# A change to a kernel

A Trainium2 kernel in raw Bass. Each change is traced through the code before it is run; then its result is given, and at the end why.

## The inputs

From the reference program:

~~~python
kernel_name = 'mk_macaron_d1_jaxref_r8_90f93d'
~~~

The reference program's inputs, by name, type and shape:

~~~text
L0_attn_input_sequence: float32 [4, 1024, 128]
L0_attn_Wk: float32 [128, 128]
L0_attn_bk: float32 [128]
L0_attn_gk: float32 [128]
L0_attn_betak: float32 [128]
L0_attn_Wq: float32 [128, 128]
L0_attn_bq: float32 [128]
L0_attn_gq: float32 [128]
L0_attn_betaq: float32 [128]
L0_attn_Wv: float32 [128, 128]
L0_attn_bv: float32 [128]
L0_attn_gv: float32 [128]
L0_attn_betav: float32 [128]
L0_ffn_wqkv: float32 [2, 128, 1536]
L0_ffn_q_scale: float32 [2, 64]
L0_ffn_k_scale: float32 [2, 64]
L0_ffn_wo: float32 [2, 512, 128]
L0_ffn_ln_g: float32 [2, 128]
L0_ffn_ln_b: float32 [2, 128]
L0_ffn_w1: float32 [2, 128, 682]
L0_ffn_b1: float32 [2, 682]
L0_ffn_w2: float32 [2, 341, 128]
L0_ffn_b2: float32 [2, 128]
~~~

## The kernel

This version passes the check below. Parts that the changes do not touch are left out, as marked.

~~~python
from contextlib import ExitStack
import numpy as np
import concourse.bass as bass
from concourse import mybir
ALU = mybir.AluOpType
ACT = mybir.ActivationFunctionType
AX = mybir.AxisListType.X
F32 = mybir.dt.float32
BF16 = mybir.dt.bfloat16
F32R = mybir.dt.float32r
P = 128
DIM = 128
HEADS = 8
DH = 64
WIN = 64
INNER = HEADS * DH
HID = DIM * 4 * 2 // 3
DEPTH = 2
SEQS = 4
SLEN = 1024
TILES = SLEN // P
ITERS = DEPTH * SEQS
NT = ITERS * TILES
PAIRS = HEADS // 2
CH = [(0, 128), (128, 128), (256, HID - 256)]
EPS = 1e-5
QK_SCALE = float(DH) ** 0.5
HALF = TILES // 2
TH, QKV, TQK, ATT, WO, FFN_IN = 1, 2, 4, 5, 6, 7
BURST = TILES + FFN_IN - 1
LAST = (ITERS - 1) * TILES + BURST
KQV, LN_OUT, LN_IN = 0, 3 * TILES, 4 * TILES
SLOTS = 5 * TILES
class Tile:
    def __init__(self, it, c, stack):
        self.it, self.c = it, c
        self.i = c % TILES
        self.first = stack * NT
    def count(self, back=0, every=1, unit=1):
        c = self.c - back + self.first
        k = (c // every + 1) * unit
        return k if self.it is None else self.it * (TILES // every * unit) + k
    def loads(self):
        k = self.c // TILES
        layer = (k if self.it is None else self.it + k) // SEQS
        return layer + (self.first // NT * DEPTH + 1)
def need(eng, sem, count):
    if not isinstance(count, int) or count > 0:
        eng.wait_ge(sem, count)
def pipeline(eng, step, stack):
    def tile_of(it, g):
        def f(skew):
            c = g - skew
            if it is None and not 0 <= c < NT:
                return None
            return Tile(it, c, stack)
        return f
    def burst_of(it, g):
        if (g - BURST) % TILES or (it is None and g < BURST):
            return None
        n = (g - BURST) // TILES + stack * ITERS
        return n if it is None else it + n
    for g in range(TILES):
        step(tile_of(None, g), burst_of(None, g), None)
    with eng.Fori(1, ITERS) as it:
        for j in range(TILES):
            step(tile_of(it, j), burst_of(it, j), burst_of(it, j - 1))
    for g in range(NT, LAST + 2):
        step(tile_of(None, g), burst_of(None, g), burst_of(None, g - 1))
def build(nc, x_in, w_attn, b_attn, kq_gain, v_gain, wqkv, qk_gain, wo_in, ln_gb, w1_in, b1_in, w2_in,
          b2_in, rope_in, mask_in, ident_in, out):
    stream = nc.dram_tensor("stream", [DEPTH + 1, SEQS, SLEN + 1, DIM], F32, kind="Internal").ap()
    rope_d = nc.dram_tensor("rope_d", [DEPTH, P, TILES, 2, 2, DH], F32, kind="Internal").ap()
    qkv_d = nc.dram_tensor("qkv_d", [DEPTH, P, 2, 3 * INNER], F32, kind="Internal").ap()
    w1_d = nc.dram_tensor("w1_d", [DEPTH, P, 2, 2 * HID], F32, kind="Internal").ap()
    mid = nc.dram_tensor("mid", [SEQS, SLEN, DIM], F32, kind="Internal").ap()
    with ExitStack() as ctx:
        def sb(name, shape, dt=F32):
            return ctx.enter_context(nc.sbuf_tensor(name, shape, dt))
        def ps(name, cols):
            return ctx.enter_context(nc.psum_tensor(name, [P, cols], F32))
        def sem(name):
            return ctx.enter_context(nc.semaphore(name))
        def sems(name, n):
            return [sem(f"{name}{k}") for k in range(n)]
# ... lines 86 to 89 left out
        zeros = sb("zeros", [P, DIM])
# ... lines 91 to 93 left out
        w_o = sb("w_o", [P, PAIRS, DIM])
        w_1 = sb("w_1", [P, 2, 2 * HID])
        w_2 = sb("w_2", [P, 3, DIM])
# ... lines 97 to 101 left out
        b_2 = sb("b_2", [P, DIM])
# ... lines 103 to 109 left out
        x_mid = sb("x_mid", [P, TILES, DIM])
        x_b2 = sb("x_b2", [P, TILES, DIM])
        x_new = sb("x_new", [P, TILES, DIM])
# ... lines 113 to 121 left out
        q_r = sb("q_r", [P, 2, INNER])
        k_a = sb("k_a", [P, INNER])
        k_r = sb("k_r", [P, 2, INNER])
# ... lines 125 to 135 left out
        oT = sb("oT", [P, PAIRS, P])
# ... lines 137 to 144 left out
        act2 = sb("act2", [P, 2, 3, HALF * P])
# ... lines 146 to 157 left out
        QK = ps("QK", 1024)
        VB = ps("VB", 512)
        SC = ps("SC", 1024)
        TT = ps("TT", 1024)
        OB = ps("OB", 512)
# ... lines 163 to 172 left out
        s_wow = sem("s_wow")
        s_ffnw = sem("s_ffnw")
# ... lines 175 to 179 left out
        s_hl = sem("s_hl")
# ... lines 181 to 183 left out
        s_sq = sem("s_sq")
# ... lines 185 to 191 left out
        s_rot = sem("s_rot")
        s_qr = sem("s_qr")
        s_ka = sem("s_ka")
        s_kr = sem("s_kr")
        s_tqk = sem("s_tqk")
# ... lines 197 to 202 left out
        s_tp = sem("s_tp")
# ... lines 204 to 209 left out
        s_oT = sem("s_oT")
        s_y = sem("s_y")
        s_xm = sem("s_xm")
        s_xb2 = sem("s_xb2")
# ... lines 214 to 222 left out
        s_w1 = sem("s_w1")
        s_gelu = sem("s_gelu")
        s_act2 = sem("s_act2")
        s_w2 = sem("s_w2")
        s_xn = sem("s_xn")
        s_st = sem("s_st")
        g_in = sems("g_in", SEQS)
        g_fin = sems("g_fin", SEQS)
        g_ld = sem("g_ld")
# ... lines 232 to 277 left out
        def fr(ap):
            return ap.bitcast(F32R)
        def product(mm, dst, left, right):
            for k, (a, b) in enumerate(((0, 0), (0, 1), (1, 0))):
                last = mm(dst, fr(left(a)), fr(right(b)), start=(k == 0), stop=(k == 2))
            return last
        def flat(buf):
            return buf[:].rearrange("p t c -> p (t c)") if len(buf.shape) == 3 else buf[:]
        def tokens(buf):
            return buf[:] if len(buf.shape) == 3 else buf[:].rearrange("p (t c) -> p t c", t=TILES)
        def banks(k):
            src = TT if k % 2 == 0 else QK
            return src[:, 0:512], src[:, 512:1024]
        def qk(ap):
            return ap.rearrange("p (t h d) -> p t h d", t=2, d=DH)
        def rows(ap):
            return ap.rearrange("(t p) c -> p t c", p=P)
        def stack_done(eng, stack):
            eng.wait_ge(s_st, (stack + 1) * ITERS * 32 + 16)
        @block.sync
        def _(sp):
            for s in range(SEQS):
                sp.dma_start(arrived[s][:], rows(x_in[s])).then_inc(g_in[s], 16)
            for dst, src in ((rope_raw, rope_in.rearrange("p t a b d -> p (t a b d)")), (qkv_raw[0], wqkv[0]),
                             (qkv_raw[1], wqkv[1]), (ident[:], ident_in), (mask_f[:], mask_in),
# ... lines 303 to 309 left out
                             (gains[:, :, :, 1, 32:64], qk_gain[:, :, 0:32].partition_broadcast(P))):
                sp.dma_start(dst, src).then_inc(s_w, 16)
            sp.dma_start(b_1raw[:], b1_in).then_inc(s_w, 16)
            sp.wait_ge(s_zero, ZEROED)
            sp.dma_start(stream[:, :, 0, :].rearrange("l s c -> (l s) c"), zeros[0:(DEPTH + 1) * SEQS, :]).then_inc(s_st, 16)
            def store_tables(l):
                for part in range(2):
                    sp.dma_start(rope_d[l, :, part * HALF:part * HALF + HALF].rearrange("p t a b d -> p t (a b d)"),
                                 rope_of[l][part]).then_inc(s_tab, 16)
                    sp.dma_start(qkv_d[l, :, part], qkv_of[l][part]).then_inc(s_tab, 16)
                    sp.dma_start(w1_d[l, :, part], w1_of[l][part]).then_inc(s_tab, 16)
            def load_rope(l, i):
                sp.dma_start(rope[:, i], rope_d[l, :, i]).then_inc(s_rope[i], 16)
            def load_ffn(l, whole=True):
                if whole:
                    sp.dma_start(w_1[:], w1_d[l]).then_inc(s_ffnw, 16)
                sp.dma_start(b_1[:], b_1all[:, l]).then_inc(s_ffnw, 16)
                sp.dma_start(b_2[:], b_2all[:, l]).then_inc(s_ffnw, 16)
                for c, (at, n) in enumerate(CH):
                    sp.dma_start(w_2[0:n, c, :], w2_in[l, at:at + n, :]).then_inc(s_ffnw, 16)
            def load_qkv(l):
                sp.dma_start(w_qkv[:], qkv_d[l]).then_inc(s_qkvw, 16)
            def load_wo(l):
                sp.dma_start(w_o[:], wo_in[l].rearrange("(c p) n -> p c n", p=P)).then_inc(s_wow, 16)
            def loads(t, l, s):
                i, k = t.i, t.i % 4
                base = P * i
                sp.dma_start(x_att[:, i, :], stream[l, s, base + 1:base + 1 + P, :]).then_inc(s_x[i], 16)
                sp.dma_start(h[:, k, 0:64], stream[l, s, base + 1:base + 1 + P, 0:64]).then_inc(s_h[k], 16)
                sp.dma_start(h[:, k, 64:128], stream[l, s, base:base + P, 64:128]).then_inc(s_h[k], 16)
            def moves(tile):
                if t := tile(QKV):
                    a, k = t.i % 2, t.i
                    need(sp, s_vown, t.count())
                    sp.dma_start(v_prev[0:64, k, :], v_own[0:64, k, :]).then_inc(s_vlo[a], 16)
                    sp.dma_start(v_prev[64:128, (k + 1) % TILES, :], v_own[64:128, k, :]).then_inc(s_vup[a], 16)
                if t := tile(WO):
                    i, k = t.i, t.i % 4
                    need(sp, s_xm, t.count())
                    sp.dma_start(h2[:, k, 0:64], x_mid[:, i, 0:64]).then_inc(s_h2[k], 16)
                    sp.dma_start(h2[1:128, k, 64:128], x_mid[0:127, i, 64:128]).then_inc(s_h2[k], 16)
                    before = x_mid[127:128, i - 1, 64:128] if i else zeros[0:1, 0:64]
                    sp.dma_start(h2[0:1, k, 64:128], before).then_inc(s_h2[k], 16)
            def store(l, s, n):
                for half in range(2):
                    need(sp, s_xn, n * 2 + (half + 1))
                    a, b = half * HALF, (half + 1) * HALF
                    sp.dma_start(rows(stream[l + 1, s, 1 + a * P:1 + b * P, :]), x_new[:, a:b, :]).then_inc(s_st, 16)
            def stack(k):
                first = k * ITERS
                def iteration(it, c, l, s, lb, sb_, at=(), after_burst=None):
                    for j in range(TILES):
                        def tile(skew):
                            n = j - skew + c
                            return Tile(it, n, k) if it is not None or 0 <= n < NT else None
                        if l is not None:
                            if not isinstance(l, int) or l > 0:
                                if j == 0:
                                    need(sp, s_st, (first - 1 + (c // TILES if it is None else it)) * 32 + 16)
                            loads(tile(0), l, s)
                        for when, do in at:
                            if when == j:
                                do()
                        moves(tile)
                        if j == BURST - TILES and lb is not None:
                            store(lb, sb_, (c // TILES if it is None else it) - 1 + first)
                            if after_burst:
                                after_burst()
                def wait_tile(s_, n, unit=1):
                    need(sp, s_, (n + k * NT + 1) * unit)
                if k == 0:
# ... lines 381 to 386 left out
                    sp.wait_ge(s_w, N_CONST)
                    sp.wait_ge(s_b1, 1)
                    load_ffn(0, whole=False)
                    sp.wait_ge(g_sto, 16 * SEQS)
                    sp.wait_ge(s_st, 16)
                iteration(None, 0, 0, 0, None, None)
                if k == 0:
                    sp.wait_ge(s_rope[TILES - 1], 1)
                    sp.wait_ge(s_qkvw, 1)
                    sp.wait_ge(s_ffnw, 96 - 15)
                    store_tables(0)
                with sp.Fori(1, SEQS - 1) as it:
                    iteration(it, 0, 0, it, 0, it - 1)
                sp.wait_ge(s_tab, DEPTH * 6 * 16)
                m = (SEQS - 1) * TILES
                def rope_after(i):
                    def do():
                        wait_tile(s_rot, m + i)
                        load_rope(1, i)
                    return do
                iteration(None, m, 0, SEQS - 1, 0, SEQS - 2,
                          [(i + 3, rope_after(i)) for i in range(TILES - 3)])
                def after_qkv():
                    wait_tile(s_v, m + TILES - 1)
                    load_qkv(1)
                def after_wo():
                    wait_tile(s_y, m + TILES - 1)
                    load_wo(1)
                iteration(None, m + TILES, 1, 0, 0, SEQS - 1,
                          [(0, rope_after(5)), (1, rope_after(6)), (2, after_qkv), (2, rope_after(7)), (6, after_wo)],
                          lambda: load_ffn(1))
                with sp.Fori(SEQS + 1, ITERS) as it:
                    iteration(it, 0, 1, it - SEQS, 1, it - SEQS - 1)
                for g in range(NT, LAST + 1):
                    moves(lambda skew: Tile(None, g - skew, k) if 0 <= g - skew < NT else None)
                store(1, SEQS - 1, first + ITERS - 1)
            stack(0)
            stack_done(sp, 0)
            def attention_loads(s):
                sp.dma_start(x_att[:], rows(x_in[s])).then_inc(g_ld, 16)
                sp.dma_start(x_b2[:], rows(stream[DEPTH, s, 1:, :])).then_inc(g_ld, 16)
            def attention(s, more):
                if more:
                    sp.wait_ge(g_x1, s + 1)
                    attention_loads(s + 1)
                sp.wait_ge(g_x2, (s + 1) * TILES)
                sp.dma_start(rows(mid[s]), x_2[:]).then_inc(g_sto, 16)
                sp.wait_ge(g_y, s * 2 + (SEQS + 2))
                sp.dma_start(rows(stream[0, s, 1:, :]), x_new[:]).then_inc(g_sto, 16)
# ... lines 436 to 438 left out
            for i in range(TILES):
                load_rope(0, i)
            load_ffn(0)
            with sp.Fori(0, SEQS - 1) as s:
                attention(s, True)
            attention(SEQS - 1, False)
            sp.wait_ge(g_sto, SEQS * 3 * 16)
# ... lines 446 to 457 left out
        def _(pe):
            mm = nc.tensor.matmul
            def transpose(dst, src):
                return nc.tensor.transpose(dst, src, ident[:])
# ... lines 462 to 471 left out
            def probs_transposed(t, half):
                pe.wait_ge(s_p, t.count(unit=2) + (half - 1))
                for hd in range(4 * half, 4 * half + 4):
                    last = transpose(TT[:, hd * P:hd * P + P], probs[:, t.i % 2, hd, :])
                last.then_inc(s_tp, 1)
            def masked(t, bank):
                m = 1 if t.i == 0 else 0
                mm(SC[:, bank * 512:bank * 512 + 512], ident_b[:],
                   mask_b[:, m:m + 1, :].to_broadcast([P, 4, P]), start=True, stop=False,
                   skip_group_check=True)
# ... lines 482 to 494 left out
                            last = mm(sc[q, e, c, 0:keys.shape[1], :], qT[d, b, c, q], keys,
                                      start=False, stop=True, skip_group_check=True)
                last.then_inc(s_s, 1)
            def step(stack):
                def f(tile, burst, before):
                    if t := tile(TQK):
                        b = t.i % 2
                        pe.wait_ge(s_qr, t.count())
                        pe.wait_ge(s_kr, t.count())
                        if t2 := tile(QKV + 1):
                            pe.wait_ge(s_rot, t2.count())
                            pe.wait_ge(s_sq, t2.count())
                        for m, src in ((1, k_r), (0, q_r)):
                            for c in range(PAIRS):
                                last = transpose(QK[:, m * 512 + c * P:m * 512 + c * P + P], src[:, b, c * P:c * P + P])
                            last.then_inc(s_tqk, 1)
                    if t := tile(ATT):
                        probs_transposed(t, 0)
                    if t := tile(WO):
                        if t.i == 0:
                            pe.wait_ge(s_wow, t.loads() * 16)
                        pe.wait_ge(s_oT, t.count())
                        if before is not None:
                            pe.wait_ge(s_xn, before * 2 + 2)
                        for c in range(PAIRS):
                            last = mm(OB[:, 0:DIM], oT[:, c, :], w_o[:, c, :], start=(c == 0), stop=(c == PAIRS - 1))
                        last.then_inc(s_y, 1)
                    if t := tile(QKV):
                        i, b = t.i, t.i % 2
                        if i == 0:
# ... lines 525 to 532 left out
                        for m, signal in ((0, s_q), (1, s_k)):
                            product(mm, QK[:, m * 512:m * 512 + 512], lambda x: hT[:, b, x, :],
                                    lambda x: w_qkv[:, x, m * 512:m * 512 + 512]).then_inc(signal, 1)
                        if t2 := tile(FFN_IN + 1):
                            pe.wait_ge(s_h2l, t2.count())
                        if before is not None:
                            pe.wait_ge(s_xn, before * 2 + 1)
                        product(mm, VB[:], lambda x: hT[:, b, x, :], lambda x: w_qkv[:, x, 1024:1536]).then_inc(s_v, 1)
                    if t := tile(ATT):
                        b = t.i % 2
# ... lines 543 to 553 left out
                    if t := tile(ATT):
                        b = t.i % 2
                        pe.wait_ge(s_pTv, t.count())
                        pe.wait_ge(s_pTa, t.count())
                        need(pe, s_xm, t.count(back=1))
                        for hd in range(HEADS):
                            for w, v in ((0, v_prev), (1, v_own)):
                                last = mm(OB[64 * w:64 * w + 64, hd * DH:hd * DH + DH],
                                          pT[:, hd % 2 * 4 + hd // 2, 64 * w:64 * w + 64], v[:, t.i, hd * DH:hd * DH + DH],
# ... lines 563 to 583 left out
                return f
            def ffn(tile, n):
                last_in = tile(FFN_IN)
                pe.wait_ge(s_ffnw, last_in.loads() * 96 - 15)
                def w1_pair(k):
                    half, c = divmod(k, 3)
                    at, m = CH[c]
                    a, g = banks(k)
                    if k >= 2:
                        pe.wait_ge(s_act2, n * 6 + (k - 1))
                    if k == 1 and (t := tile(QKV)):
                        pe.wait_ge(s_rot, t.count())
                        pe.wait_ge(s_sq, t.count())
                    if k == 3:
                        pe.wait_ge(s_h2l, last_in.count())
                    for dst, col in ((g, HID + at), (a, at)):
                        product(mm, dst[0:m], lambda x: w_1[:, x, col:col + m],
                                lambda x: h2T[:, x, half * 512:half * 512 + 512]).then_inc(s_w1, 1)
                def w2_half(half):
                    dst = VB if half == 0 else OB
                    pe.wait_ge(s_act2, n * 6 + (3 * half + 3))
                    if half == 0:
                        if t := tile(TH):
                            pe.wait_ge(s_hl, t.count())
                    elif t := tile(ATT):
                        pe.wait_ge(s_oT, t.count())
                    for q in range(HALF):
                        for c, (at, m) in enumerate(CH):
                            last = mm(dst[:, q * DIM:q * DIM + DIM], act2[0:m, half, c, q * P:q * P + P],
                                      w_2[0:m, c, :], start=(c == 0), stop=(c == 2))
                    last.then_inc(s_w2, 1)
                for k in range(6):
                    w1_pair(k)
                w2_half(0)
                w2_half(1)
            pipeline(pe, step(0), 0)
            stack_done(pe, 0)
            with pe.Fori(0, SEQS) as s:
# ... lines 622 to 670 left out
        def _(dve):
# ... lines 672 to 677 left out
            def stats(tile, slot):
                return v.bn_stats(st_g[:, slot, :], tile)
            def stats_fence(n):
                dve.wait_ge(g_st, n * 2 - 1)
                v.tensor_copy(fence[:], zeros[:, 0:1]).then_inc(g_st, 1)
            def aggregate(n, slot):
                for k in range(slot, slot + n):
                    last = v.bn_aggr(mv_g[:, k, :], st_g[:, k, :])
                last.then_inc(g_mv, 1)
            def normalise(dst, src, slot):
                for k in range(TILES):
                    m = slot + k
                    last = v.tensor_scalar(dst[:, k, :], src[:, k, :], mv_g[:, m, 0:1], rs_g[:, m:m + 1],
                                           ALU.subtract, ALU.mult)
                return last
# ... lines 693 to 706 left out
            def rotation(l, i, n):
                at = i % HALF
                return v.tensor_tensor(rope_of[l][i // HALF][:, at:at + n], rope_raw.rearrange("p (t m) -> p t m", t=TILES)[:, i:i + n],
                                       gains[:, l].rearrange("p a b d -> p (a b d)").unsqueeze(1).to_broadcast([P, n, 4 * DH]),
                                       ALU.mult)
# ... lines 712 to 732 left out
            def highest(t, half):
                dve.wait_ge(s_s, t.count())
                v.tensor_reduce(top[:, t.i % 2, 4 * half:4 * half + 4],
                                SC[:, half * 512:half * 512 + 512].rearrange("q (h k) -> q h k", h=4),
                                AX, ALU.max).then_inc(s_mx, 1)
            def shifted(t, half):
                hd = slice(4 * half, 4 * half + 4)
                dve.wait_ge(s_mx, t.count(unit=2) + (half - 1))
                v.scalar_tensor_tensor(out=shift[:, t.i % 2, hd], in0=top[:, t.i % 2, hd], scalar=-1.0,
                                       in1=qgain[:, t.i % 2, :].rearrange("p (c e) -> p e c", e=2)[:, half], op0=ALU.mult, op1=ALU.mult).then_inc(s_sh, 1)
            def clipped(t):
                b = t.i % 2
                dve.wait_ge(s_n2, t.count())
                v.tensor_scalar(clip2[:, b, 8:16], norm2[:, b, 8:16], 1e-24, None, ALU.max).then_inc(s_cl, 1)
                need(dve, s_qg, t.count(back=2))
                v.tensor_scalar(clip2[:, b, 0:8], norm2[:, b, 0:8], 1e-24, QK_SCALE ** -2,
                                ALU.max, ALU.mult).then_inc(s_cl, 1)
            def step(tile, burst, before):
                if before is not None:
                    for half in range(2):
                        dve.wait_ge(s_w2, before * 2 + (half + 1))
                        if half == 0:
                            dve.wait_ge(s_xb2, tile(FFN_IN + 1).count())
                            dve.wait_ge(s_st, before * 32 + 16)
                        src = (VB if half == 0 else OB)[:, :].rearrange("p (t c) -> p t c", t=HALF)
                        v.tensor_tensor(x_new[:, half * HALF:half * HALF + HALF, :], src,
                                        x_b2[:, half * HALF:half * HALF + HALF, :], ALU.add).then_inc(s_xn, 1)
                if t := tile(QKV + 1):
                    clipped(t)
                if t := tile(FFN_IN):
# ... lines 763 to 769 left out
                if t := tile(WO):
                    i = t.i
                    if t2 := tile(FFN_IN):
                        dve.wait_ge(s_st2, t2.count())
                    dve.wait_ge(s_y, t.count())
                    dve.wait_ge(s_x[i], t.count(every=TILES, unit=16))
                    need(dve, s_xb2, t.count(back=2))
                    v.tensor_tensor(x_mid[:, i, :], OB[:, 0:DIM], x_att[:, i, :], ALU.add).then_inc(s_xm, 1)
                if t := tile(FFN_IN):
                    if not tile(WO):
                        dve.wait_ge(s_st2, t.count())
                    v.bn_aggr(mv2[:, t.i % 2, :], st2[:, t.i % 2, :]).then_inc(s_mv2, 1)
# ... lines 782 to 922 left out
        def _(act):
            def copy(dst, src):
                return nc.scalar.activation(dst, src, ACT.Copy)
            def exponentials(t, half):
                b = t.i % 2
                act.wait_ge(s_sh, t.count(unit=2) + (half - 1))
                for hd in range(4 * half, 4 * half + 4):
                    last = nc.scalar.activation(probs[:, b, hd, :], SC[:, hd * P:hd * P + P], ACT.Exp,
                                                bias=shift[:, b, hd:hd + 1], scale=qgain[:, b, hd % 4 * 2 + half:hd % 4 * 2 + half + 1],
                                                accum_out=psums[:, b, hd:hd + 1])
                last.then_inc(s_p, 1)
            def step(tile, burst, before):
                if t := tile(TQK):
                    b = t.i % 2
                    act.wait_ge(s_tqk, t.count(unit=2) - 1)
                    need(act, s_s, t.count(back=1))
                    copy(kT[:, :, 2 * b:2 * b + 2, :].rearrange("d c s k -> d c (s k)"),
                         QK[:, 512:1024].rearrange("d (c t) -> d c t", c=PAIRS)).then_inc(s_kT, 1)
                    act.wait_ge(s_tqk, t.count(unit=2))
                    copy(qT[:, b], QK[:, 0:512].rearrange("d (c t) -> d c t", c=PAIRS)).then_inc(s_qT, 1)
                if t := tile(ATT):
                    exponentials(t, 1)
                if t := tile(QKV):
                    b = t.i % 2
                    act.wait_ge(s_v, t.count())
                    need(act, s_o, t.count(back=TILES - 1))
                    if t.it is not None or t.c >= 2:
                        act.wait_ge(s_vlo[b], t.count(back=2, every=2, unit=16))
                        act.wait_ge(s_vup[b], t.count(back=2, every=2, unit=16))
                    copy(v_own[:, t.i, :], VB[:]).then_inc(s_vown, 1)
                if t := tile(ATT):
                    act.wait_ge(s_tp, t.count(unit=2))
                    need(act, s_o, t.count(back=1))
                    copy(pT[:, 4:8, :], TT[:, 512:1024].rearrange("k (h q) -> k h q", h=4)).then_inc(s_pTa, 1)
                if t := tile(QKV):
                    need(act, s_n2, t.count(back=1))
                    act.wait_ge(s_rot, t.count())
                    nc.scalar.activation(sq[:], QK[:], ACT.Square).then_inc(s_sq, 1)
                if t := tile(TQK):
                    need(act, s_tp, t.count(back=2, unit=2))
                    need(act, s_rsum, t.count(back=2))
                    exponentials(t, 0)
                if t := tile(TH):
                    act.wait_ge(s_th, t.count())
                    if t2 := tile(FFN_IN):
                        act.wait_ge(s_th2, t2.count())
                    need(act, s_v, t.count(back=2))
                    copy(fr(hT[:, t.i % 2, 0, :]), VB[:, 0:P]).then_inc(s_hT, 1)
                if t := tile(FFN_IN):
                    act.wait_ge(s_th2, t.count())
                    copy(fr(h2T[:, 0, t.i * P:t.i * P + P]), VB[:, P:2 * P]).then_inc(s_h2T, 1)
                if t := tile(ATT):
                    act.wait_ge(s_to, t.count())
                    need(act, s_y, t.count(back=1))
                    copy(oT[:], OB[:].rearrange("d (c t) -> d c t", c=PAIRS)).then_inc(s_oT, 1)
                if burst is not None:
                    n = burst
                    for k in range(6):
                        c = k % 3
                        m = CH[c][1]
                        act.wait_ge(s_w1, n * 12 + (2 * k + 1))
                        if k >= 2:
                            act.wait_ge(s_act2, n * 6 + (k - 1))
                        nc.scalar.activation(gelu[0:m, k % 2, :], banks(k)[1][0:m], ACT.Gelu,
                                             bias=b_1[0:m, 3 + c:4 + c]).then_inc(s_gelu, 1)
# ... lines 988 to 1022 left out
        def _(pool):
            g = nc.gpsimd
            pool.wait_ge(s_zero, ZEROED)
            def rstd(slot, lot):
                own = slice(slot, slot + TILES)
                pool.wait_ge(g_mv, lot)
                g.tensor_tensor(ve_g[:, own], mv_g[:, own, 1], epsilon[:, 0:TILES], ALU.add).then_inc(g_ve, 1)
                pool.wait_ge(g_ve, lot)
                g.tensor_tensor(rs_g[:, own], ve_g[:, own], mhalf[:, 0:TILES], ALU.pow).then_inc(g_rs, 1)
# ... lines 1032 to 1034 left out
            for l in range(DEPTH):
                last = g.tensor_scalar(w_1ln[:, l, :], w_1raw[:, l, :], ln_gb_sb[:, 0, l:l + 1], None, ALU.mult)
            last.then_inc(s_fold, 1)
            def step(tile, burst, before):
                if t := tile(FFN_IN):
                    i, b = t.i, t.i % 2
                    need(pool, s_mv2, t.count())
                    g.tensor_tensor(ve2[:, b, :], mv2[:, b, 1:2], epsilon[:, 0:1], ALU.add).then_inc(s_ve2, 1)
                    pool.wait_ge(s_ve2, t.count())
                    g.tensor_tensor(rstd2[:, b, :], ve2[:, b, :], mhalf[:, 0:1], ALU.pow).then_inc(s_rs2, 1)
                    if i == 0:
                        pool.wait_ge(s_ffnw, t.loads() * 96 - 15)
                        k = t.count(back=TILES, every=TILES, unit=2)
                        need(pool, s_xn, k)
                    pool.wait_ge(s_xm, t.count())
                    g.tensor_tensor(x_b2[:, i, :], x_mid[:, i, :], b_2[:], ALU.add).then_inc(s_xb2, 1)
                if t := tile(QKV + 1):
                    b = t.i % 2
                    pool.wait_ge(s_cl, t.count(unit=2) - 1)
                    g.tensor_tensor(rnorm[:, b, :], clip2[:, b, 8:16], mhalf[:, 0:8], ALU.pow).then_inc(s_rn, 1)
                    pool.wait_ge(s_rn, t.count())
                    pool.wait_ge(s_ka, t.count())
                    need(pool, s_tqk, t.count(back=2, unit=2))
                    g.tensor_tensor(k_r[:, b, :].rearrange("p (h d) -> p h d", h=HEADS),
                                    k_a[:].rearrange("p (h d) -> p h d", h=HEADS),
                                    rnorm[:, b, :].unsqueeze(2).to_broadcast([P, HEADS, DH]), ALU.mult).then_inc(s_kr, 1)
                    pool.wait_ge(s_cl, t.count(unit=2))
                    need(pool, s_p, t.count(back=2, unit=2))
                    g.tensor_tensor(qgain[:, b, :], clip2[:, b, 0:8], mhalf[:, 0:8], ALU.pow).then_inc(s_qg, 1)
                if t := tile(QKV):
                    b = t.i % 2
                    pool.wait_ge(s_rot, t.count())
                    need(pool, s_tqk, t.count(back=2, unit=2))
                    g.tensor_tensor(q_r[:, b, :], rope_c[:, 0:512], rope_s[:, 0:512], ALU.add).then_inc(s_qr, 1)
                    need(pool, s_kr, t.count(back=1))
                    g.tensor_tensor(k_a[:], rope_c[:, 512:1024], rope_s[:, 512:1024], ALU.add).then_inc(s_ka, 1)
            pipeline(pool, step, 0)
            stack_done(pool, 0)
            with pool.Fori(0, SEQS) as s:
                rstd(LN_IN, s * 5 + (SEQS + 1))
# ... lines 1075 to 1087 left out
ZEROED = 5
N_CONST = 16 * 16
# ... lines 1090 to 1114 left out
    return (np.ascontiguousarray(rope), np.ascontiguousarray(mask), np.eye(P, dtype=f))
def kernel(**inputs):
# ... lines 1117 to 1119 left out
    A, L = "L0_attn_", "L0_ffn_"
# ... lines 1121 to 1139 left out
    args = [nc.dram_tensor(k, v.shape, mybir.dt.from_np(v.dtype), kind="ExternalInput").ap() for k, v in arrays.items()]
    out = nc.dram_tensor("out", [SEQS, SLEN, DIM], F32, kind="ExternalOutput").ap()
# ... lines 1142 to 1145 left out
~~~

## The check

Each version is built for the chip and then run in the instruction-level simulator with its race detector on. The run must end, and the outputs must be finite and agree with the reference within bounds. A version can fail by a data race, a semaphore race, a deadlock, NaN or inf, wrong values, a read of memory that it has not written, or a refusal by the build. The simulator fills memory that was never written with NaN and refuses most reads of bytes that still belong to an earlier tile.

## Change 1, to the kernel above

~~~diff
--- before.py
+++ after.py
@@ -28,7 +28,8 @@
 HALF = TILES // 2
 TH, QKV, TQK, ATT, WO, FFN_IN = 1, 2, 4, 5, 6, 7
 BURST = TILES + FFN_IN - 1
-LAST = (ITERS - 1) * TILES + BURST
+W2 = BURST + 1
+LAST = NT - 1 + W2
 KQV, LN_OUT, LN_IN = 0, 3 * TILES, 4 * TILES
 SLOTS = 5 * TILES
 class Tile:
@@ -56,17 +57,17 @@
             return Tile(it, c, stack)
         return f
     def burst_of(it, g):
-        if (g - BURST) % TILES or (it is None and g < BURST):
+        if (g - BURST) % TILES or (it is None and not BURST <= g < NT + BURST):
             return None
         n = (g - BURST) // TILES + stack * ITERS
         return n if it is None else it + n
-    for g in range(TILES):
-        step(tile_of(None, g), burst_of(None, g), None)
-    with eng.Fori(1, ITERS) as it:
+    for g in range(2 * TILES):
+        step(tile_of(None, g), burst_of(None, g))
+    with eng.Fori(2, ITERS) as it:
         for j in range(TILES):
-            step(tile_of(it, j), burst_of(it, j), burst_of(it, j - 1))
-    for g in range(NT, LAST + 2):
-        step(tile_of(None, g), burst_of(None, g), burst_of(None, g - 1))
+            step(tile_of(it, j), burst_of(it, j))
+    for g in range(NT, LAST + 1):
+        step(tile_of(None, g), burst_of(None, g))
 def build(nc, x_in, w_attn, b_attn, kq_gain, v_gain, wqkv, qk_gain, wo_in, ln_gb, w1_in, b1_in, w2_in,
           b2_in, rope_in, mask_in, ident_in, out):
     stream = nc.dram_tensor("stream", [DEPTH + 1, SEQS, SLEN + 1, DIM], F32, kind="Internal").ap()
@@ -225,7 +226,9 @@
         s_act2 = sem("s_act2")
         s_w2 = sem("s_w2")
         s_xn = sem("s_xn")
-        s_st = sem("s_st")
+        s_w2w = sem("s_w2w")
+        s_z = sem("s_z")
+        s_st = sems("s_st", 2)
         g_in = sems("g_in", SEQS)
         g_fin = sems("g_fin", SEQS)
         g_ld = sem("g_ld")
@@ -293,7 +296,8 @@
         def rows(ap):
             return ap.rearrange("(t p) c -> p t c", p=P)
         def stack_done(eng, stack):
-            eng.wait_ge(s_st, (stack + 1) * ITERS * 32 + 16)
+            for half in range(2):
+                eng.wait_ge(s_st[half], (stack + 1) * ITERS * 16)
         @block.sync
         def _(sp):
             for s in range(SEQS):
@@ -311,7 +315,7 @@
                 sp.dma_start(dst, src).then_inc(s_w, 16)
             sp.dma_start(b_1raw[:], b1_in).then_inc(s_w, 16)
             sp.wait_ge(s_zero, ZEROED)
-            sp.dma_start(stream[:, :, 0, :].rearrange("l s c -> (l s) c"), zeros[0:(DEPTH + 1) * SEQS, :]).then_inc(s_st, 16)
+            sp.dma_start(stream[:, :, 0, :].rearrange("l s c -> (l s) c"), zeros[0:(DEPTH + 1) * SEQS, :]).then_inc(s_z, 16)
             def store_tables(l):
                 for part in range(2):
                     sp.dma_start(rope_d[l, :, part * HALF:part * HALF + HALF].rearrange("p t a b d -> p t (a b d)"),
@@ -325,8 +329,9 @@
                     sp.dma_start(w_1[:], w1_d[l]).then_inc(s_ffnw, 16)
                 sp.dma_start(b_1[:], b_1all[:, l]).then_inc(s_ffnw, 16)
                 sp.dma_start(b_2[:], b_2all[:, l]).then_inc(s_ffnw, 16)
+            def load_w2(l):
                 for c, (at, n) in enumerate(CH):
-                    sp.dma_start(w_2[0:n, c, :], w2_in[l, at:at + n, :]).then_inc(s_ffnw, 16)
+                    sp.dma_start(w_2[0:n, c, :], w2_in[l, at:at + n, :]).then_inc(s_w2w, 16)
             def load_qkv(l):
                 sp.dma_start(w_qkv[:], qkv_d[l]).then_inc(s_qkvw, 16)
             def load_wo(l):
@@ -350,31 +355,28 @@
                     sp.dma_start(h2[1:128, k, 64:128], x_mid[0:127, i, 64:128]).then_inc(s_h2[k], 16)
                     before = x_mid[127:128, i - 1, 64:128] if i else zeros[0:1, 0:64]
                     sp.dma_start(h2[0:1, k, 64:128], before).then_inc(s_h2[k], 16)
-            def store(l, s, n):
-                for half in range(2):
-                    need(sp, s_xn, n * 2 + (half + 1))
-                    a, b = half * HALF, (half + 1) * HALF
-                    sp.dma_start(rows(stream[l + 1, s, 1 + a * P:1 + b * P, :]), x_new[:, a:b, :]).then_inc(s_st, 16)
+            def store(l, s, half, n):
+                need(sp, s_xn, n * TILES + HALF * (half + 1))
+                a, b = half * HALF, (half + 1) * HALF
+                sp.dma_start(rows(stream[l + 1, s, 1 + a * P:1 + b * P, :]), x_new[:, a:b, :]).then_inc(s_st[half], 16)
             def stack(k):
                 first = k * ITERS
-                def iteration(it, c, l, s, lb, sb_, at=(), after_burst=None):
+                def iteration(it, c, l, s, lb, sb_, at=()):
                     for j in range(TILES):
                         def tile(skew):
                             n = j - skew + c
                             return Tile(it, n, k) if it is not None or 0 <= n < NT else None
                         if l is not None:
-                            if not isinstance(l, int) or l > 0:
-                                if j == 0:
-                                    need(sp, s_st, (first - 1 + (c // TILES if it is None else it)) * 32 + 16)
+                            if j == 0 and (not isinstance(l, int) or l > 0):
+                                for half in range(2):
+                                    need(sp, s_st[half], (first + (c // TILES if it is None else it) - SEQS + 1) * 16)
                             loads(tile(0), l, s)
                         for when, do in at:
                             if when == j:
                                 do()
                         moves(tile)
-                        if j == BURST - TILES and lb is not None:
-                            store(lb, sb_, (c // TILES if it is None else it) - 1 + first)
-                            if after_burst:
-                                after_burst()
+                        if lb is not None and j % HALF == (W2 + HALF - 1) % HALF:
+                            store(lb, sb_, j // HALF, (c // TILES if it is None else it) - 2 + first)
                 def wait_tile(s_, n, unit=1):
                     need(sp, s_, (n + k * NT + 1) * unit)
                 if k == 0:
@@ -387,16 +389,17 @@
                     sp.wait_ge(s_w, N_CONST)
                     sp.wait_ge(s_b1, 1)
                     load_ffn(0, whole=False)
+                    load_w2(0)
                     sp.wait_ge(g_sto, 16 * SEQS)
-                    sp.wait_ge(s_st, 16)
+                    sp.wait_ge(s_z, 16)
                 iteration(None, 0, 0, 0, None, None)
                 if k == 0:
                     sp.wait_ge(s_rope[TILES - 1], 1)
                     sp.wait_ge(s_qkvw, 1)
-                    sp.wait_ge(s_ffnw, 96 - 15)
+                    sp.wait_ge(s_ffnw, 48 - 15)
                     store_tables(0)
-                with sp.Fori(1, SEQS - 1) as it:
-                    iteration(it, 0, 0, it, 0, it - 1)
+                iteration(None, TILES, 0, 1, None, None)
+                iteration(None, 2 * TILES, 0, 2, 0, 0)
                 sp.wait_ge(s_tab, DEPTH * 6 * 16)
                 m = (SEQS - 1) * TILES
                 def rope_after(i):
@@ -404,7 +407,7 @@
                         wait_tile(s_rot, m + i)
                         load_rope(1, i)
                     return do
-                iteration(None, m, 0, SEQS - 1, 0, SEQS - 2,
+                iteration(None, m, 0, SEQS - 1, 0, SEQS - 3,
                           [(i + 3, rope_after(i)) for i in range(TILES - 3)])
                 def after_qkv():
                     wait_tile(s_v, m + TILES - 1)
@@ -412,14 +415,25 @@
                 def after_wo():
                     wait_tile(s_y, m + TILES - 1)
                     load_wo(1)
-                iteration(None, m + TILES, 1, 0, 0, SEQS - 1,
-                          [(0, rope_after(5)), (1, rope_after(6)), (2, after_qkv), (2, rope_after(7)), (6, after_wo)],
-                          lambda: load_ffn(1))
-                with sp.Fori(SEQS + 1, ITERS) as it:
-                    iteration(it, 0, 1, it - SEQS, 1, it - SEQS - 1)
-                for g in range(NT, LAST + 1):
+                def after_ffn_in():
+                    need(sp, s_act2, (first + SEQS) * 6)
+                    wait_tile(s_xb2, m + TILES - 1)
+                    load_ffn(1)
+                def after_w2():
+                    wait_tile(s_w2, m + TILES - 1)
+                    load_w2(1)
+                iteration(None, m + TILES, 1, 0, 0, SEQS - 2,
+                          [(0, rope_after(5)), (1, rope_after(6)), (2, after_qkv), (2, rope_after(7)), (6, after_wo),
+                           (7, after_ffn_in)])
+                iteration(None, m + 2 * TILES, 1, 1, 0, SEQS - 1, [(7, after_w2)])
+                with sp.Fori(SEQS + 2, ITERS) as it:
+                    iteration(it, 0, 1, it - SEQS, 1, it - SEQS - 2)
+                for j in range(W2):
+                    g = NT + j
                     moves(lambda skew: Tile(None, g - skew, k) if 0 <= g - skew < NT else None)
-                store(1, SEQS - 1, first + ITERS - 1)
+                    if j % HALF == (W2 + HALF - 1) % HALF:
+                        n = j // TILES
+                        store(1, SEQS - 2 + n, j % TILES // HALF, ITERS - 2 + n + first)
             stack(0)
             stack_done(sp, 0)
             def attention_loads(s):
@@ -439,6 +453,7 @@
             for i in range(TILES):
                 load_rope(0, i)
             load_ffn(0)
+            load_w2(0)
             with sp.Fori(0, SEQS - 1) as s:
                 attention(s, True)
             attention(SEQS - 1, False)
@@ -496,7 +511,7 @@
                                       start=False, stop=True, skip_group_check=True)
                 last.then_inc(s_s, 1)
             def step(stack):
-                def f(tile, burst, before):
+                def f(tile, burst):
                     if t := tile(TQK):
                         b = t.i % 2
                         pe.wait_ge(s_qr, t.count())
@@ -510,12 +525,24 @@
                             last.then_inc(s_tqk, 1)
                     if t := tile(ATT):
                         probs_transposed(t, 0)
+                    if t := tile(W2):
+                        i = t.i
+                        if i == 0:
+                            pe.wait_ge(s_w2w, t.loads() * 48)
+                        if i % HALF == 0:
+                            need(pe, s_act2, t.count(every=TILES, unit=6) - 3 * (1 - i // HALF))
+                        if t2 := tile(WO):
+                            pe.wait_ge(s_oT, t2.count())
+                        else:
+                            pe.wait_ge(s_xn, t.count(back=1))
+                        for c, (at, m) in enumerate(CH):
+                            last = mm(OB[:, P:2 * P], act2[0:m, i // HALF, c, i % HALF * P:i % HALF * P + P],
+                                      w_2[0:m, c, :], start=(c == 0), stop=(c == 2))
+                        last.then_inc(s_w2, 1)
                     if t := tile(WO):
                         if t.i == 0:
                             pe.wait_ge(s_wow, t.loads() * 16)
                         pe.wait_ge(s_oT, t.count())
-                        if before is not None:
-                            pe.wait_ge(s_xn, before * 2 + 2)
                         for c in range(PAIRS):
                             last = mm(OB[:, 0:DIM], oT[:, c, :], w_o[:, c, :], start=(c == 0), stop=(c == PAIRS - 1))
                         last.then_inc(s_y, 1)
@@ -535,8 +562,6 @@
                                     lambda x: w_qkv[:, x, m * 512:m * 512 + 512]).then_inc(signal, 1)
                         if t2 := tile(FFN_IN + 1):
                             pe.wait_ge(s_h2l, t2.count())
-                        if before is not None:
-                            pe.wait_ge(s_xn, before * 2 + 1)
                         product(mm, VB[:], lambda x: hT[:, b, x, :], lambda x: w_qkv[:, x, 1024:1536]).then_inc(s_v, 1)
                     if t := tile(ATT):
                         b = t.i % 2
@@ -556,6 +581,8 @@
                         pe.wait_ge(s_pTv, t.count())
                         pe.wait_ge(s_pTa, t.count())
                         need(pe, s_xm, t.count(back=1))
+                        if t2 := tile(W2):
+                            pe.wait_ge(s_xn, t2.count())
                         for hd in range(HEADS):
                             for w, v in ((0, v_prev), (1, v_own)):
                                 last = mm(OB[64 * w:64 * w + 64, hd * DH:hd * DH + DH],
@@ -584,7 +611,7 @@
                 return f
             def ffn(tile, n):
                 last_in = tile(FFN_IN)
-                pe.wait_ge(s_ffnw, last_in.loads() * 96 - 15)
+                pe.wait_ge(s_ffnw, last_in.loads() * 48 - 15)
                 def w1_pair(k):
                     half, c = divmod(k, 3)
                     at, m = CH[c]
@@ -599,23 +626,8 @@
                     for dst, col in ((g, HID + at), (a, at)):
                         product(mm, dst[0:m], lambda x: w_1[:, x, col:col + m],
                                 lambda x: h2T[:, x, half * 512:half * 512 + 512]).then_inc(s_w1, 1)
-                def w2_half(half):
-                    dst = VB if half == 0 else OB
-                    pe.wait_ge(s_act2, n * 6 + (3 * half + 3))
-                    if half == 0:
-                        if t := tile(TH):
-                            pe.wait_ge(s_hl, t.count())
-                    elif t := tile(ATT):
-                        pe.wait_ge(s_oT, t.count())
-                    for q in range(HALF):
-                        for c, (at, m) in enumerate(CH):
-                            last = mm(dst[:, q * DIM:q * DIM + DIM], act2[0:m, half, c, q * P:q * P + P],
-                                      w_2[0:m, c, :], start=(c == 0), stop=(c == 2))
-                    last.then_inc(s_w2, 1)
                 for k in range(6):
                     w1_pair(k)
-                w2_half(0)
-                w2_half(1)
             pipeline(pe, step(0), 0)
             stack_done(pe, 0)
             with pe.Fori(0, SEQS) as s:
@@ -747,16 +759,7 @@
                 need(dve, s_qg, t.count(back=2))
                 v.tensor_scalar(clip2[:, b, 0:8], norm2[:, b, 0:8], 1e-24, QK_SCALE ** -2,
                                 ALU.max, ALU.mult).then_inc(s_cl, 1)
-            def step(tile, burst, before):
-                if before is not None:
-                    for half in range(2):
-                        dve.wait_ge(s_w2, before * 2 + (half + 1))
-                        if half == 0:
-                            dve.wait_ge(s_xb2, tile(FFN_IN + 1).count())
-                            dve.wait_ge(s_st, before * 32 + 16)
-                        src = (VB if half == 0 else OB)[:, :].rearrange("p (t c) -> p t c", t=HALF)
-                        v.tensor_tensor(x_new[:, half * HALF:half * HALF + HALF, :], src,
-                                        x_b2[:, half * HALF:half * HALF + HALF, :], ALU.add).then_inc(s_xn, 1)
+            def step(tile, burst):
                 if t := tile(QKV + 1):
                     clipped(t)
                 if t := tile(FFN_IN):
@@ -773,8 +776,15 @@
                         dve.wait_ge(s_st2, t2.count())
                     dve.wait_ge(s_y, t.count())
                     dve.wait_ge(s_x[i], t.count(every=TILES, unit=16))
-                    need(dve, s_xb2, t.count(back=2))
+                    need(dve, s_xb2, t.count(back=TILES))
                     v.tensor_tensor(x_mid[:, i, :], OB[:, 0:DIM], x_att[:, i, :], ALU.add).then_inc(s_xm, 1)
+                if t := tile(W2):
+                    i = t.i
+                    dve.wait_ge(s_w2, t.count())
+                    dve.wait_ge(s_xb2, t.count())
+                    if i % HALF == 0:
+                        need(dve, s_st[i // HALF], t.count(back=TILES, every=TILES, unit=16))
+                    v.tensor_tensor(x_new[:, i, :], OB[:, P:2 * P], x_b2[:, i, :], ALU.add).then_inc(s_xn, 1)
                 if t := tile(FFN_IN):
                     if not tile(WO):
                         dve.wait_ge(s_st2, t.count())
@@ -931,7 +941,7 @@
                                                 bias=shift[:, b, hd:hd + 1], scale=qgain[:, b, hd % 4 * 2 + half:hd % 4 * 2 + half + 1],
                                                 accum_out=psums[:, b, hd:hd + 1])
                 last.then_inc(s_p, 1)
-            def step(tile, burst, before):
+            def step(tile, burst):
                 if t := tile(TQK):
                     b = t.i % 2
                     act.wait_ge(s_tqk, t.count(unit=2) - 1)
@@ -1035,19 +1045,13 @@
             for l in range(DEPTH):
                 last = g.tensor_scalar(w_1ln[:, l, :], w_1raw[:, l, :], ln_gb_sb[:, 0, l:l + 1], None, ALU.mult)
             last.then_inc(s_fold, 1)
-            def step(tile, burst, before):
+            def step(tile, burst):
                 if t := tile(FFN_IN):
                     i, b = t.i, t.i % 2
                     need(pool, s_mv2, t.count())
                     g.tensor_tensor(ve2[:, b, :], mv2[:, b, 1:2], epsilon[:, 0:1], ALU.add).then_inc(s_ve2, 1)
                     pool.wait_ge(s_ve2, t.count())
                     g.tensor_tensor(rstd2[:, b, :], ve2[:, b, :], mhalf[:, 0:1], ALU.pow).then_inc(s_rs2, 1)
-                    if i == 0:
-                        pool.wait_ge(s_ffnw, t.loads() * 96 - 15)
-                        k = t.count(back=TILES, every=TILES, unit=2)
-                        need(pool, s_xn, k)
-                    pool.wait_ge(s_xm, t.count())
-                    g.tensor_tensor(x_b2[:, i, :], x_mid[:, i, :], b_2[:], ALU.add).then_inc(s_xb2, 1)
                 if t := tile(QKV + 1):
                     b = t.i % 2
                     pool.wait_ge(s_cl, t.count(unit=2) - 1)
@@ -1068,6 +1072,13 @@
                     g.tensor_tensor(q_r[:, b, :], rope_c[:, 0:512], rope_s[:, 0:512], ALU.add).then_inc(s_qr, 1)
                     need(pool, s_kr, t.count(back=1))
                     g.tensor_tensor(k_a[:], rope_c[:, 512:1024], rope_s[:, 512:1024], ALU.add).then_inc(s_ka, 1)
+                if t := tile(FFN_IN):
+                    i = t.i
+                    if i == 0:
+                        pool.wait_ge(s_ffnw, t.loads() * 48 - 15)
+                    pool.wait_ge(s_xm, t.count())
+                    need(pool, s_xn, t.count(back=TILES))
+                    g.tensor_tensor(x_b2[:, i, :], x_mid[:, i, :], b_2[:], ALU.add).then_inc(s_xb2, 1)
             pipeline(pool, step, 0)
             stack_done(pool, 0)
             with pool.Fori(0, SEQS) as s:
~~~

### Trace

1. Hunks in order.
 - Constants: `W2 = BURST + 1` = 15, `LAST` = 64-1+15 = 78.
 - `pipeline`: 16 static steps, `Fori(2, 8)`, tail g = 64..78; `before` is gone.
 - Semaphores: new `s_w2w`, `s_z`; `s_st` becomes two.
 - `stack_done`: waits on both halves.
 - SP: the zero row signals `s_z`; `load_w2` is split out of `load_ffn`; stores go per half; iterations 1 and 2 are static; `after_ffn_in` and `after_w2` are new; the tail changes.
 - PE: a per-tile W2 matmul into `OB[:, P:2 * P]`; an `s_xn` wait before the attention output; `w2_half` and its waits removed.
 - DVE: per-tile `x_new` add; the x_mid wait becomes `back=TILES`.
 - ACT: signature only.
 - Pool: the `x_b2` add moves to the end of the step and waits on `s_xn`.

2. Pipeline indices. At it=2, j=0, skew 15: c = -15, and `count` = 16-15+1 = 2, which is tile 1 at g=16, correct. `burst_of`: g=14 gives 0; it=2, j=6 gives (6-14)//8+2 = 1, which is g=22; tail g=70 gives 7; g=78 is stopped by `g < NT + BURST` (78). Closed.

3. SP stores. `j % HALF == (15+3) % 4 = 2` gives j=2 and 6. At c=16, g=18, W2 tile 3 is the newest, and the wait is `s_xn` >= 4; at g=22 it is 8. Iterations c=24, 32, 40 store sequences 1, 2, 3 with n = 1, 2, 3. The loop it=6, 7 stores n = 4, 5 as layer 1 sequences 0, 1. The tail j = 2, 6, 10, 14 gives n = 6, 6, 7, 7. Eight stores per half, matching `ITERS * 16` = 128.

4. Can two stores in flight share one `s_st[half]`? DVE waits `need(dve, s_st[i // HALF], t.count(back=TILES, every=TILES, unit=16))`: tile 8 waits 16, tile 16 waits 32. Store n+1 needs `s_xn` from after that wait, so store n has landed. The layer 1 loads wait (it-4+1)*16: at it=4, 16, and at it=7, 64, for stores issued two iterations earlier. Closed.

5. Weight counts. `load_ffn(0, whole=False)` now gives 32 on `s_ffnw`. The old constant, 81 against 80 from five DMAs, implies one further increment of 1, so the sum is 33 = 48-15. Layer 1 adds 48: 81 = 96-15. `s_w2w` gets 48 per load and the wait is `loads() * 48`. `after_ffn_in` at g=39 waits for `s_act2` >= 24 (burst 3, step 38) and `s_xb2` >= 32 (tile 31, step 38). `after_w2` at g=47 waits for `s_w2` >= 32 (step 46). Neither needs SP's own later steps by the printed lines. Closed.

6. x_b2 and x_mid. Pool writes tile c+8 of x_b2 at step c+15, after `need(pool, s_xn, t.count(back=TILES))`; the DVE add of tile c precedes `s_mv2` in that same DVE step, so no cycle forms. x_mid's Pool reader is closed by `s_xb2` with `back=TILES`. The h2 copies that read x_mid are seen through the FFN_IN statistics, whose lines are left out; no verdict rests there.

7. OB bank. Step g: W2 writes columns 128..255 after `s_oT` of tile g-6, then WO writes 0..127. DVE reads OB only after `s_y`, which follows both. The attention output then waits `s_xm` and `s_xn`. In the tail without WO, `s_xn` with `back=1` orders each write after the preceding read. WO's `start` clears written bits over the bank but, per the Trainium skill's page on PSUM, not the data; the W2 group is already finished. Closed.

8. act2 reuse. Burst n+1 falls in step 22+8n, where W2 reads i=7 of iteration n. DVE waits `s_w2` for that tile before its left-out lines, where its burst part must lie. Reads wait `s_act2` 6n+3 at i=0 and 6n+6 at i=4. Closed as far as printed.

9. Waits removed with `w2_half`. The old function held `pe.wait_ge(s_act2, n * 6 + (3 * half + 3))`, so PE left the burst having seen 6n+6. What did that protect besides act2? `banks(k)` puts k=4 in TT and k=5 in QK: a in `QK[:, 0:512]`, gate in `QK[:, 512:1024]`. Now the last wait in `ffn` is `if k >= 2: pe.wait_ge(s_act2, n * 6 + (k - 1))`, at k=5: 6n+4, covering k = 0..3 only. The consumers of k=4 and k=5 are no longer waited for.

10. Does something else order PE's next write to QK? Take burst 0 at g=14; the next step is g=15. Its first block is TQK, tile 11, which writes `QK[:, m * 512 + ...]`, m=1 first. Its waits are all printed:
 - `s_qr` >= 12: Pool step 13 (QKV is skew 2).
 - `s_kr` >= 12: Pool step 14, skew 3, fed by `s_cl` from `clipped`, printed near the top of DVE's step 14.
 - `s_rot` and `s_sq` >= 13 (tile 12): the burst already waits for these at k=1, `pe.wait_ge(s_rot, t.count())`, and ACT's Square precedes its burst.
 None follows the gelu or gating of k=5. The gelu at k=5 waits only `s_w1` >= 11 and `s_act2` >= 4, then reads `QK[:, 512:1024]`; PE issues the a product and then transposes into the same columns.

11. Could the left-out end of `f` hide an order? The call of `ffn` lies in the missing lines 563 to 583. It cannot stand before the scores: ACT's `exponentials(t, 0)` precedes its burst and needs them, while PE's k=2 needs gelu results. The old `s_hl`, `s_oT` and `s_h2l` waits also place the TH, ATT and FFN_IN work ahead of it. Nothing needed is left to stand after the call, and the removed wait was inside `ffn`. That no wait follows the call is a reading of the structure.

12. TT likewise: `probs_transposed(t, 0)` at step 15 waits `s_p` for the first half only, raised in ACT's step 14 before its burst, then writes `TT[:, 0:512]`, the a bank of k=4. W2 at i=0 waits for `s_act2` only up to 3, and it comes after both writes. So k=4 is exposed too. Per the Trainium skill's page on PSUM, a PE write and another engine's read of one bank and quadrant are not arbitrated.

13. Weighing. Counts, stores, reloads, OB and x_b2 close. The fault is the `s_act2` 6n+6 wait lost with `w2_half`: from step 15, PE transposes overwrite QK with nothing ordering them after ACT's gelu read and the gating read of k=5, and TT similarly. The ordering is absent on every schedule, so the detector should meet a PSUM race first; wrong values would be the consequence. Forecast: a data race.

Verdict before the run: it fails with a data race (chance of passing: 7 in 100).

### Result

The version failed with a data race.

~~~text
PsumBankConflict: PSUM bank conflict (core 0): DVE READ(TT) and the earlier PE WRITE(TT) both use PSUM bank 5, partitions 0-31, and nothing orders them: the earlier instruction is PE instruction #801 and engine DVE is only synchronized with PE instructions through #783.
Prior Instruction I-2775 :  PE Matmult out=[dt.float32@TT_set+384:[[1024, 128], [1, 128]]] in=[dt.float32@ident_set:[[128, 128], [1, 128]], dt.float32@probs_set+384:[[2048, 128], [1, 128]]] start_tensor_calc=True stop_tensor_calc=True is_transpose=True tile_size=(128, 128) tile_position=(0, 0)  update:S[s_tp]++1
Current Instruction I-7981 : DVE TensorScalarPtr wait:S[s_w1]>=10 out=[dt.float32@act2_set+2048:[[3072, 128], [1, 512]]] in=[dt.float32@TT_set:[[1024, 128], [1, 512]], dt.float32@b_1_set+1:[[6, 128], [1, 1]], dt.float32@gelu_set:[[1024, 128], [1, 512]]] op0=AluOpType.add reverse0=False op1=AluOpType.mult reverse1=False apply_transpose=False is_tensor_scalar_addr=False is_scalar_tensor_tensor=True is_tensor_tensor_scan=False negate_second_output=False  update:S[s_act2]++1
~~~

## Trying a fix

Steps 9 and 12 found this fault. PE #801 is the last first-half `probs_transposed` write, `TT_set+384`, updating `s_tp`; DVE's gating at `s_w1` >= 10 is k=4 of burst 0. PE needs burst-end `s_act2` >= 6n+6, which also covers k=5 in QK.

~~~diff
--- before.py
+++ after.py
@@ -629,4 +629,5 @@
                 for k in range(6):
                     w1_pair(k)
+                pe.wait_ge(s_act2, n * 6 + 6)
             pipeline(pe, step(0), 0)
             stack_done(pe, 0)
~~~

The wait orders later PE writes to TT and QK after every gating read of the burst, and each gating follows its gelu. The old `w2_half(1)` held the same count before leaving `ffn`, and DVE's new `s_w2` wait is served by PE earlier in the step, so a cycle is unlikely. The counts of stores and weight loads close. What remains is a second fault in left-out lines, such as a VB reader once held by `s_hl`. Chance of passing: 80 in 100.

The patched version passed the check.

The pass bears out the cause: with the six gatings of a burst awaited at the end of `ffn`, no conflict on TT or QK remains; the patched version was not run on a chip. The patch cures the fault. The TT pair alone needs 6n+5, but the next step's TQK writes QK first and needs 6n+6. It gives up the overlap of the last burst's k=4 and k=5 gatings with step 71's W2 matmuls, which need 6n+3.

## Why change 1 failed

In the passing kernel `w2_half(1)` waited `n * 6 + (3 * half + 3)` on `s_act2`, so PE left `ffn` only after all six gatings of the burst. The deciding rule is that accesses by PE and DVE to one PSUM bank and quadrant must be ordered. The Trainium skill's PSUM page says the hardware does not arbitrate them, and here PE can also replace the a product before it is read, so a chip would be harmed (not run).

The trace in hindsight. The forecast was right. Steps 9 and 12 decided it, and both hold. Step 11 was "a reading of the structure" over left-out lines; the message puts PE #801 after the last PE instruction that DVE had waited for, which agrees with it but does not prove it. Steps 6 and 8 also leaned on left-out lines; the patched version keeps those accesses and passed. The QK fault of step 10 was not the one reported; the wait at the end of `ffn` closes it too.

To carry over. When a block is removed from an engine's stream, list every wait inside it and ask which other buffers those waits protected; here a wait for `act2` also kept the PSUM banks of the last two product pairs from being overwritten.
